# A change to a kernel

A Trainium2 kernel in raw Bass. Each change is traced through the code before it is run; then its result is given, and at the end why.

## The inputs

The reference program's inputs, by name, type and shape:

~~~text
x: float32 [64, 32, 512]
itok_B_8_3872: int32 [64]
L0_cond_log_dt: float32 [32]
L0_cond_C: float32 [32, 64, 2]
L0_cond_log_A_real: float32 [32, 64]
L0_cond_A_imag: float32 [32, 64]
L0_cond_D: float32 [32]
L0_ffn_w_gate: float32 [1376, 512]
L0_ffn_w_up: float32 [1376, 512]
L0_ffn_w_down: float32 [512, 1376]
L0_ffn_s_gate: float32 [1]
L0_ffn_s_up: float32 [1]
L0_ffn_s_down: float32 [1]
~~~

## The kernel

This version passes the check below. Parts that the changes do not touch are left out, as marked.

~~~python
from contextlib import ExitStack
import concourse.bass as bass
from concourse import mybir
P = 128
ALU = mybir.AluOpType
ACT = mybir.ActivationFunctionType
AX = mybir.AxisListType
BF16 = mybir.dt.bfloat16
F32 = mybir.dt.float32
I32 = mybir.dt.int32
I16 = mybir.dt.int16
ROUND = 1.5 * 2.0 ** 23
EPS = 1e-5
SQRT7 = 7.0 ** 0.5
LOG2E = 1.4426950408889634
LN2_HI, LN2_LO = 0.693145751953125, 1.42860677e-06
TWO_PI = (6.28125, 0.0019352436065673828, 6.3618434e-08)
HALF_PI = 1.5707963267948966
def adaln_ffn(nc, x, length, log_dt, C, log_A_real, A_imag, Dskip,
              w_gate, w_up, w_down, s_gate, s_up, s_down, out):
    B, H, L = x.shape
    N = log_A_real.shape[1]
    I = w_gate.shape[0]
    assert B * 2 == P and L == 4 * P and N * 2 == P and w_gate.shape[1] == L
    T = B * H // P
    KB = L // P
    IB = -(-I // P)
    IR = I - (IB - 1) * P
    HG = H // 2
    JB = 32
    JA = L // JB
    CH = [(0, 416), (416, 512), (928, I - 928)]
    NC = len(CH)
    IG = -(-IB // 2)
    SPLIT = 6
    IT_SPLIT = 6
    k_back = nc.dram_tensor("k_back", [H, L + P], F32, kind="Internal")
    with ExitStack() as ctx:
        def sb(name, shape, dt=F32):
            return ctx.enter_context(nc.sbuf_tensor(name, shape, dt))
        def psum(name):
            return ctx.enter_context(nc.psum_tensor(name, [P, 512], F32))
        def sem(name):
            return ctx.enter_context(nc.semaphore(name))
        gate_ps = [psum("gate_ps0"), psum("gate_ps1")]
        up_ps = [psum("up_ps0"), psum("up_ps1")]
        tr_act_ps = psum("tr_act_ps")
        tr_dve_ps = psum("tr_dve_ps")
        conv_ps = psum("conv_ps")
        down_ps = psum("down_ps")
        wt_ps = [up_ps[0], up_ps[1], gate_ps[0], gate_ps[1]]
        COPY_ACT, COPY_DVE = (0, 1, 5, 6, 7, 9, 11), (2, 3, 4, 8, 10)
        ident = sb("ident", [P, P])
        ident_bf = sb("ident_bf", [P, P], BF16)
        averaging = sb("averaging", [P, P])
        zeros = sb("zeros", [HG, P])
        round_col = sb("round_col", [P, 1])
        steps = sb("steps", [P, L])
# ... lines 59 to 88 left out
        k_sb = sb("k_sb", [3 * 32, HG, JB])
        raw = [sb("raw_gate", [P, IB, L]), sb("raw_up", [P, IB, L]), sb("raw_down", [P, KB, I])]
        w_int = [sb("int_gate", [P, IB, L], I16), sb("int_up", [P, IB, L], I16),
                 sb("int_down", [P, KB, IB * P], I16)]
        w_bits = [t[:].bitcast(BF16) for t in w_int]
        down_int = w_int[0][:].rearrange("p c k -> p (c k)").rearrange("p (k c t) -> p k c t", k=KB, c=IB)
        gate_t = sb("gate_t", [P, KB, I], BF16)
        up_t = sb("up_t", [P, KB, I], BF16)
        down_t = sb("down_t", [P, IB, L], BF16)
        wsum = sb("wsum", [P, 3, 2])
# ... lines 99 to 135 left out
        rest_loaded = sem("rest_loaded")
        w_loaded = [[sem(f"w_loaded{m}{i}") for i in range(2)] for m in range(3)]
        x_loaded = [sem(f"x_loaded{p}") for p in range(2)]
        res_loaded = [sem(f"res_loaded{p}") for p in range(2)]
# ... lines 140 to 159 left out
        w_mean_ps = sem("w_mean_ps")
        winv_ready = sem("winv_ready")
        w_rounded = [[sem(f"w_rounded{m}{i}") for i in range(2)] for m in range(3)]
        w_turned = sem("w_turned")
        w_dve_copied = sem("w_dve_copied")
        w_act_copied = sem("w_act_copied")
        down_loaded = [sem(f"down_loaded{k}") for k in range(KB)]
        down_copied = sem("down_copied")
        xt_turned = sem("xt_turned")
        xt_copied = sem("xt_copied")
        conv_done = sem("conv_done")
        y_masked = sem("y_masked")
        y_summed = sem("y_summed")
# ... lines 173 to 188 left out
        def wait(eng, s, v):
            if not isinstance(v, int) or v > 0:
                eng.wait_ge(s, v)
        def weight_part(m, i):
            if m == 2:
                return slice(None), slice(i * KB // 2, (i + 1) * KB // 2), slice(0, I)
            return slice(None), slice(0, SPLIT) if i == 0 else slice(SPLIT, IB), slice(None)
        def in_dram(t, tile, half):
            return t[:, bass.ds(2 * tile + half, 1), :].rearrange("b h s -> b (h s)")
        def half_rows(half):
            return slice(half * B, (half + 1) * B)
        LOOP0, LOOP1 = 2, T - 2
        def iterations(eng, body, last=T):
            for m in range(last + 1):
                body(m, m // 2, m % 2, m)
        def inner_blocks(k):
            m, g = k // IG, k % IG
            c0, c1 = 2 * g * P, min((2 * g + 2) * P, I)
            bank = wt_ps[k % 4][:].bitcast(I16).rearrange("p (k c) -> p k c", k=KB)
            return (gate_t, up_t)[m][:, :, c0:c1], bank[:, :, 0:c1 - c0]
        def q_bank(n):
            return tr_act_ps if isinstance(n, int) and n == 0 else tr_dve_ps
        def copies_before(c, mine):
            groups = -(-(CH[c][0] + CH[c][1]) // (2 * P))
            return max([0] + [i + 1 for i, k in enumerate(mine) if k % IG < groups])
        PAR_LOADS, REST_LOADS = 5, 5
        K_EARLY = 4
        K_PARTS = [(0, 0, K_EARLY), (0, K_EARLY, HG), (1, 0, HG)]
        block = ctx.enter_context(nc.Block())
        @block.sync
        def _(sp):
            for dst, src in (
                (par_in[:, 0], log_A_real.rearrange("(g h) n -> h g n", g=2)),
                (par_in[:, 1], A_imag.rearrange("(g h) n -> h g n", g=2)),
                (c_in[:].rearrange("h g n c -> h g (n c)"), C.rearrange("(g h) n c -> h g (n c)", g=2)),
            ):
                sp.dma_start(dst, src).then_inc(par_loaded, 16)
            def load_x(tile, p):
                for half in range(2):
                    sp.dma_start(x_in[p][half_rows(half), :], in_dram(x, tile, half)).then_inc(x_loaded[p], 16)
            def load_inner(m, w):
                full = w[0:(IB - 1) * P, :].rearrange("(c p) k -> p c k", p=P)
                sp.dma_start(raw[m][:, 0:SPLIT, :], full[:, 0:SPLIT, :]).then_inc(w_loaded[m][0], 16)
                sp.dma_start(raw[m][:, SPLIT:IB - 1, :], full[:, SPLIT:, :]).then_inc(w_loaded[m][1], 16)
                sp.dma_start(raw[m][0:IR, IB - 1, :], w[(IB - 1) * P:I, :]).then_inc(w_loaded[m][1], 16)
            load_inner(0, w_gate)
            load_inner(1, w_up)
            load_x(0, 0)
            load_x(1, 1)
            sp.wait_ge(zeros_ready, 1)
            for g in range(2):
                heads = k_back.ap()[g * HG:(g + 1) * HG]
                sp.dma_start(heads[:, L:L + P], zeros[:]).then_inc(k_zeroed, 16)
            def load_toep(tile, p):
                src = bass.AP(k_back, (2 * tile) * (L + P), [[1, P], [L + P, 2], [1, L]])
                sp.dma_start(toep[p][:], src).then_inc(toep_loaded[p], 16)
            def store_k(i):
                g, h0, h1 = K_PARTS[i]
                sp.wait_ge(k_ready, i + 1)
                dst = k_back.ap()[g * HG + h0:g * HG + h1, 0:L].rearrange("h (a b) -> a h b", b=JB)
                sp.dma_start(dst, k_sb[32 * i:32 * i + JA, h0:h1, :]).then_inc(k_stored[i], 16)
            store_k(0)
            sp.wait_ge(k_zeroed, 32)
            sp.wait_ge(k_stored[0], 16)
            load_toep(0, 0)
            load_toep(1, 1)
            down_rows = w_down.rearrange("(c p) i -> p c i", p=P)
            def load_down(i):
                s = weight_part(2, i)
                sp.dma_start(raw[2][s], down_rows[s]).then_inc(w_loaded[2][i], 16)
            load_down(0)
            store_k(1)
            store_k(2)
            load_down(1)
            sp.wait_ge(k_stored[1], 16)
            sp.wait_ge(k_stored[2], 16)
            def load_ahead(n, p):
                sp.wait_ge(xt_turned, n - 1)
                load_x(n, p)
                sp.wait_ge(conv_done, n - 1)
                load_toep(n, p)
            def turn_down(i):
                sp.wait_ge(w_rounded[2][i], 1)
                for k in range(i * KB // 2, (i + 1) * KB // 2):
                    sp.dma_start_transpose(down_int[:, k], w_int[2][:, k]).then_inc(down_loaded[k], 16)
            load_ahead(2, 0)
            sp.wait_ge(pads_ready, 3)
            def body(m, j, p, k):
                if 1 <= k < T:
                    sp.wait_ge(inter_quant, m)
                    wait(sp, it_dve_copied, m - 1)
                    sp.dma_start_transpose(it_int[:], inter_q[:]).then_inc(it_loaded, 16)
                if k == 1:
                    turn_down(0)
                if k >= 2:
                    sp.wait_ge(out_ready, m - 1)
                    for half in range(2):
                        sp.dma_start(in_dram(out, m - 2, half), o_sb[p][half_rows(half), :]).then_inc(stored[p], 16)
                if k < T - 3:
                    load_ahead(m + 3, 1 - p)
                if k is None or k < T:
                    for half in range(2):
                        sp.dma_start(x_res[p][half_rows(half), :], in_dram(x, m, half)).then_inc(res_loaded[p], 16)
                if k == 0:
                    turn_down(1)
            iterations(sp, body, T + 1)
            for p in range(2):
                sp.wait_ge(stored[p], 32 * (T // 2))
        @block.gpsimd
        def _(pool):
# ... lines 299 to 304 left out
            for m in range(2):
                nc.gpsimd.memset(raw[m][IR:P, IB - 1, :], 0.0).then_inc(pads_ready, 1)
                pool.wait_ge(pads_ready, m + 1)
            nc.gpsimd.memset(w_int[2][:, :, I:IB * P], 0).then_inc(pads_ready, 1)
            steps_done = [0]
            def step(ins):
                ins.then_inc(pool_step, 1)
                steps_done[0] += 1
                pool.wait_ge(pool_step, steps_done[0])
            def both(a):
                return a.broadcast_to([P, 2, HG])
            tt = nc.gpsimd.tensor_tensor
            pool.wait_ge(cs_inputs, 1)
# ... lines 318 to 327 left out
            for i in range(3):
                g, h0, h1 = K_PARTS[i]
                last = 32 * i + JA - 1
                pool.dma_start(d_tail[last:last + 1, h0:h1, JB - 1],
                               Dskip[g * HG + h0:g * HG + h1].rearrange("(a h) -> a h", a=1),
                               allow_slow_non_contiguous=True).then_inc(d_loaded, 16)
            pool.wait_ge(w_loaded[1][1], 32)
            for dst, src in (
                (len_i[0:B], length.rearrange("(b a) -> b a", a=1)),
# ... lines 337 to 340 left out
            ):
                pool.dma_start(dst, src).then_inc(rest_loaded, 16)
        @block.tensor
        def _(pe):
# ... lines 345 to 349 left out
            mm.then_inc(par_turned, 1)
            def mean(m):
                if m < 2:
                    pe.wait_ge(w_summed, (2, 4)[m])
                else:
                    pe.wait_ge(w_summed, 5)
                    pe.wait_ge(dve_summed, 1)
                wait(pe, winv_ready, m)
                for i in range(2):
                    mm = pe.matmul(down_ps[:, m:m + 1], averaging[:], wsum[:, m, i:i + 1],
                                   start=(i == 0), stop=(i == 1))
                mm.then_inc(w_mean_ps, 1)
            def xt(n, j, p):
                pe.wait_ge(x_loaded[p], 32 * (j + 1))
                wait(pe, xt_copied, n)
                for i in range(KB):
                    mm = pe.transpose(tr_act_ps[:, i * P:(i + 1) * P], x_in[p][:, i * P:(i + 1) * P], ident[:])
                mm.then_inc(xt_turned, 1)
            def conv(n, j, p):
                pe.wait_ge(xt_copied, n + 1)
                pe.wait_ge(toep_loaded[p], 16 * (j + 1))
                wait(pe, y_masked, n)
                for i in range(KB):
                    for half in range(2):
                        mm = pe.matmul(conv_ps[half * B:(half + 1) * B, 0:L - i * P],
                                       x_t[:, i, half * B:(half + 1) * B], toep[p][:, half, i * P:L],
                                       start=(i == 0), stop=(i == KB - 1))
                mm.then_inc(conv_done, 1)
            def qt(n):
                pe.wait_ge(y_rounded, n + 1)
                if isinstance(n, int) and n == 0:
                    pe.wait_ge(xt_copied, 2)
                if isinstance(n, int) and n == 1:
                    pe.wait_ge(k_ready, 3)
                wait(pe, q_copied, n)
                for i in range(KB):
                    mm = pe.transpose(q_bank(n)[:, i * P // 2:(i + 1) * P // 2].bitcast(BF16),
                                      y_low[:, i * P:(i + 1) * P], ident_bf[:])
                mm.then_inc(q_turned, 1)
            def copied(k):
                if k in COPY_ACT:
                    pe.wait_ge(w_act_copied, COPY_ACT.index(k) + 1)
                else:
                    pe.wait_ge(w_dve_copied, COPY_DVE.index(k) + 1)
            def turn_inner(m, g0, groups):
                for g in groups:
                    k = g0 + g
                    pe.wait_ge(w_rounded[m][0 if 2 * g + 2 <= SPLIT else 1], 1)
                    if k >= 4:
                        copied(k - 4)
                    bank = wt_ps[k % 4][:].bitcast(BF16).rearrange("p (k c) -> p k c", k=KB)
                    for c in range(2 * g, min(2 * g + 2, IB)):
                        r = P if c < IB - 1 else IR
                        o = (c - 2 * g) * P
                        for i in range(KB):
                            mm = pe.transpose(bank[:, i, o:o + r], w_bits[m][0:r, c, i * P:(i + 1) * P],
                                              ident_bf[0:r, 0:r])
                    mm.then_inc(w_turned, 1)
            def keep_clock(n):
                for _ in range(n):
                    pe.matmul(conv_ps[:], ident_bf[:], steps[:, 0:L // 2].bitcast(BF16), start=True, stop=True)
            mean(0)
            pe.wait_ge(ident_ready, 1)
            pe.wait_ge(par_copied, 1)
            turn_inner(0, 0, range(3))
            keep_clock(4)
            pe.wait_ge(tables_ready, 1)
            def k_head(i, h):
                g = K_PARTS[i][0]
                dst = tr_dve_ps[32 * i:32 * i + JA, h * JB:(h + 1) * JB]
                return pe.matmul(dst, ka[g][:, h], kb[g][:, h], start=True, stop=True)
            for h in range(K_EARLY):
                mm = k_head(0, h)
            mm.then_inc(k_summed, 1)
            mean(1)
            pe.wait_ge(tables_ready, 2)
            for h in range(HG):
                k_head(2, h)
                if h >= K_EARLY:
                    mm = k_head(1, h)
            mm.then_inc(k_summed, 1)
            xt(0, 0, 0)
            turn_inner(0, 0, range(3, IG))
            turn_inner(1, IG, range(0, 2))
            keep_clock(4)
            conv(0, 0, 0)
            xt(1, 0, 1)
            turn_inner(1, IG, range(2, IG))
            qt(0)
            def products(m, p, c, k):
                c0, cn = CH[c]
                bank = (NC * p + c) % 2
                pe.wait_ge(q_copied, m + 1)
                if k == 0:
                    wait(pe, w_dve_copied, copies_before(c, COPY_DVE))
                    pe.wait_ge(w_act_copied, copies_before(c, COPY_ACT))
                wait(pe, relu_done, NC * m + c - 1)
                wait(pe, inter_ready, NC * m + c - 1)
                for i in range(KB):
                    pe.matmul(gate_ps[bank][:, 0:cn], q_t[p][:, i, :], gate_t[:, i, c0:c0 + cn],
                              start=(i == 0), stop=(i == KB - 1))
                    mm = pe.matmul(up_ps[bank][:, 0:cn], q_t[p][:, i, :], up_t[:, i, c0:c0 + cn],
                                   start=(i == 0), stop=(i == KB - 1))
                mm.then_inc(gu_done, 1)
            def turn_last():
                pe.wait_ge(y_masked, T)
                keep_clock(8)
                pe.wait_ge(last_quant, 1)
                pe.wait_ge(xt_copied, T)
                for c in range(IT_SPLIT):
                    mm = pe.transpose(tr_act_ps[:, c * P // 2:(c + 1) * P // 2].bitcast(BF16),
                                      inter_q[:, c * P:(c + 1) * P].bitcast(BF16), ident_bf[:])
                mm.then_inc(it_turned, 1)
                pe.wait_ge(inter_quant, T)
                pe.wait_ge(q_copied, T)
                for c in range(IT_SPLIT, IB):
                    r = P if c < IB - 1 else IR
                    o = (c - IT_SPLIT) * P // 2
                    mm = pe.transpose(tr_dve_ps[0:r, o:o + P // 2].bitcast(BF16),
                                      inter_q[:, c * P:c * P + r].bitcast(BF16), ident_bf[:])
                mm.then_inc(it_turned, 1)
            def down(m, k):
                if k == T:
                    pe.wait_ge(it_act_copied, 1)
                else:
                    pe.wait_ge(it_dve_copied, m)
                if k == 1:
                    pe.wait_ge(down_copied, KB)
                wait(pe, out_ready, m - 1)
                for c in range(IB):
                    if c == IT_SPLIT and k == T:
                        pe.wait_ge(it_dve_copied, m)
                    r = P if c < IB - 1 else IR
                    mm = pe.matmul(down_ps[:], i_t[0:r, c, :], down_t[0:r, c, :],
                                   start=(c == 0), stop=(c == IB - 1))
                mm.then_inc(down_done, 1)
            def body(m, j, p, k):
                if k < T:
                    products(m, p, 0, k)
                    if k == 0:
                        conv(1, 0, 1)
                        mean(2)
                    products(m, p, 1, k)
                    if k < T - 2:
                        xt(m + 2, j + 1, p)
                    products(m, p, 2, k)
                if k == T:
                    turn_last()
                if k >= 2:
                    down(m, k)
                if k == 0:
                    conv(2, 1, 0)
                if k < T - 1:
                    qt(m + 1)
                if 1 <= k < T - 2:
                    conv(m + 2, j + 1, p)
                if k == 1:
                    down(m, k)
            iterations(pe, body)
        @block.scalar
        def _(act):
            def weight_sum(m, i):
                act.wait_ge(w_loaded[m][i], 16 if m == 2 or i == 0 else 32)
                nc.scalar.activation(w_bits[m][weight_part(m, i)], raw[m][weight_part(m, i)], ACT.Abs,
                                     accum_out=wsum[:, m, i:i + 1]).then_inc(w_summed, 1)
            def weight_round(m, i):
                act.wait_ge(winv_ready, m + 1)
                cut = weight_part(m, i)
                nc.scalar.activation(w_int[m][cut], raw[m][cut], ACT.Copy,
                                     scale=winv[:, m:m + 1]).then_inc(w_rounded[m][i], 1)
            def weight_copy(k):
                act.wait_ge(w_turned, k + 1)
                dst, src = inner_blocks(k)
                nc.scalar.activation(dst, src, ACT.Sign).then_inc(w_act_copied, 1)
            def xt_copy(n):
                act.wait_ge(xt_turned, n + 1)
                nc.scalar.copy(x_t[:].rearrange("p k t -> p (k t)"), tr_act_ps[:]).then_inc(xt_copied, 1)
            def y_sum(n, p):
                act.wait_ge(y_masked, n + 1)
                wait(act, q_turned, n)
                nc.scalar.activation(y_r[:], y[:], ACT.Abs, accum_out=ysum[p][:]).then_inc(y_summed, 1)
            def y_round(n):
                act.wait_ge(yscale_ready, n + 1)
                nc.scalar.activation(y_r[:], y[:], ACT.Identity, bias=round_col[:],
                                     scale=yscale[:]).then_inc(y_rounded, 1)
            for g in range(2):
                act.dma_start(ldt_in[:, g:g + 1],
                              log_dt[g * HG:(g + 1) * HG].rearrange("(h a) -> h a", a=1)).then_inc(par_loaded, 16)
            act.wait_ge(dve_consts, 1)
            nc.scalar.activation(warm[:], round_col[:], ACT.Abs)
            act.wait_ge(pads_ready, 2)
            weight_sum(0, 0)
            weight_sum(0, 1)
            weight_round(0, 0)
            weight_sum(1, 0)
            weight_sum(1, 1)
            weight_copy(0)
            weight_copy(1)
            xt_copy(0)
            weight_round(1, 1)
            weight_copy(5)
            weight_copy(6)
            weight_copy(7)
            xt_copy(1)
            y_sum(0, 0)
            weight_copy(9)
            y_round(0)
            weight_copy(11)
            weight_sum(2, 0)
            def body(m, j, p, k):
                def relu_square(c):
                    cn = CH[c][1]
                    bank = (NC * p + c) % 2
                    act.wait_ge(gu_done, NC * m + c + 1)
                    wait(act, inter_ready, NC * m + c - 1)
                    nc.scalar.activation(g2[bank][:, 0:cn], gate_ps[bank][:, 0:cn], ACT.Relu,
                                         scale=gu_scale[p][:, 0:1]).then_inc(relu_done, 1)
                    act.wait_ge(relu_done, NC * m + c + 1)
                    nc.scalar.activation(g2[bank][:, 0:cn], g2[bank][:, 0:cn],
                                         ACT.Square).then_inc(g2_ready, 1)
                if k is None or k < T:
                    act.wait_ge(yscale_ready, m + 1)
                    relu_square(0)
                if 1 <= k < T - 1:
                    y_sum(m + 1, 1 - p)
                if k == T:
                    act.wait_ge(it_turned, 1)
                    act.wait_ge(down_done, T - 1)
                    nc.scalar.copy(i_t[:, 0:IT_SPLIT, :].rearrange("p c t -> p (c t)"),
                                   tr_act_ps[:, 0:IT_SPLIT * P // 2].bitcast(I16)).then_inc(it_act_copied, 1)
                if k < T:
                    relu_square(1)
                if k == 0:
                    xt_copy(2)
                    y_sum(1, 1)
                elif k < T - 1:
                    y_round(m + 1)
                if k < T:
                    relu_square(2)
                if k == 0:
                    y_round(1)
                    weight_round(2, 0)
                elif k < T - 2:
                    xt_copy(m + 2)
            iterations(act, body)
        @block.vector
        def _(dve):
            v = nc.vector
            count = [0]
            def mark(ins):
                ins.then_inc(dve_step, 1)
                count[0] += 1
                return count[0]
            def after(n):
                dve.wait_ge(dve_step, n)
            def step(ins):
                after(mark(ins))
            v.memset(f[:, 0, :, 0], 1.0)
            v.memset(f[:, 1, :, 0], 0.0)
            v.memset(round_col[:], ROUND)
            v.memset(inter_q[:, I:IB * P], 0)
            v.memset(averaging[:], 1.0 / (I * L)).then_inc(dve_consts, 1)
            v.memset(zeros[:], 0.0).then_inc(zeros_ready, 1)
# ... lines 613 to 624 left out
            FACT = [1.0]
# ... lines 626 to 737 left out
            def times(re, im, pairs, heads, n, scalars):
                gr, gi = (c.broadcast_to([P, 2, heads, n]) for c in scalars)
                a, b = (t[:, :, 0:heads * n].rearrange("p c (h j) -> p c h j", h=heads) for t in (re, im))
                v.tensor_tensor(a, pairs, gr, ALU.mult)
                after(mark(v.tensor_tensor(b, pairs, gi, ALU.mult)))
                return a, b
            def double(k, n, heads):
                a, b = times(by_re, by_im, f[:, :, 0:heads, 1:n + 1], heads, n,
                             [f[:, c:c + 1, 0:heads, k:k + 1] for c in range(2)])
                v.tensor_tensor(f[:, 0, 0:heads, k + 1:k + n + 1], a[:, 0], b[:, 1], ALU.subtract)
                step(v.tensor_tensor(f[:, 1, 0:heads, k + 1:k + n + 1], a[:, 1], b[:, 0], ALU.add))
            def weight_mean(m, step):
                dve.wait_ge(w_mean_ps, m + 1)
                v.tensor_copy(wscale[:, m:m + 1], down_ps[:, m:m + 1])
                step(v.tensor_scalar(weps[:, m:m + 1], down_ps[:, m:m + 1], EPS, None, ALU.add))
                v.reciprocal(winv[:, m:m + 1], weps[:, m:m + 1]).then_inc(winv_ready, 1)
            k = 1
            while k < JB:
                double(k, k, 2 * HG if k < JA else HG)
                k *= 2
            weight_mean(0, step)
            dve.wait_ge(cs_ready, 1)
            by_csr, by_csi = times(by_re, by_im, f[:, :, HG:2 * HG, 0:JA], HG, JA,
                                   [cs[:, c:c + 1].rearrange("p c (h a) -> p c h a", a=1) for c in range(2)])
            def table_b(g):
                rows_g = slice(g * N, (g + 1) * N)
                v.tensor_copy(kb[g][0:N], f[rows_g, 0, 0:HG, 0:JB])
                step(v.tensor_copy(kb[g][N:P], f[rows_g, 1, 0:HG, 0:JB]))
            def table_a(g):
                rows_g = slice(g * N, (g + 1) * N)
                v.tensor_tensor(ka[g][0:N, :, ::-1], by_csr[rows_g, 0], by_csi[rows_g, 1], ALU.subtract)
                v.scalar_tensor_tensor(out=ka[g][N:P, :, ::-1], in0=by_csi[rows_g, 0], scalar=-1.0,
                                       in1=by_csr[rows_g, 1], op0=ALU.mult, op1=ALU.subtract).then_inc(tables_ready, 1)
            def weight_copy(k):
                dve.wait_ge(w_turned, k + 1)
                dst, src = inner_blocks(k)
                v.tensor_scalar(dst, src, -1.0, 1.0, ALU.max, ALU.min).then_inc(w_dve_copied, 1)
            def weight_round(m, i):
                cut = weight_part(m, i)
                v.tensor_scalar(w_int[m][cut], raw[m][cut], winv[:, m:m + 1], None,
                                ALU.mult).then_inc(w_rounded[m][i], 1)
            def down_copy(k):
                dve.wait_ge(down_loaded[k], 16)
                v.tensor_scalar(down_t[:, :, k * P:(k + 1) * P], down_int[:, k], -1.0, 1.0,
                                ALU.max, ALU.min).then_inc(down_copied, 1)
            def y_mask(n):
                dve.wait_ge(conv_done, n + 1)
                v.scalar_tensor_tensor(out=y[:], in0=steps[:], scalar=lens[:], in1=conv_ps[:, ::-1],
                                       op0=ALU.is_lt, op1=ALU.mult).then_inc(y_masked, 1)
            def y_scale(n, p, step):
                dve.wait_ge(y_summed, n + 1)
                v.tensor_scalar(beta[p][:], ysum[p][:], 1.0 / L, None, ALU.mult)
                step(v.tensor_scalar(ybe[:], ysum[p][:], 1.0 / L, EPS, ALU.mult, ALU.add))
                step(v.reciprocal(yinv[:], ybe[:]))
                v.tensor_scalar(gu_scale[p][:], wscale[:, 0:2], beta[p][:], None, ALU.mult)
                v.tensor_scalar(yscale[:], yinv[:], SQRT7, None, ALU.mult).then_inc(yscale_ready, 1)
            def q_copy(n, p):
                dve.wait_ge(q_turned, n + 1)
                v.tensor_scalar(q_t[p][:].rearrange("p k t -> p (k t)"), q_bank(n)[:, 0:L // 2].bitcast(I16),
                                -8.0, 7.0, ALU.max, ALU.min).then_inc(q_copied, 1)
            def k_copy(i):
                g, h0, h1 = K_PARTS[i]
                dve.wait_ge(k_summed, min(i, 1) + 1)
                rows_i = slice(32 * i, 32 * i + JA)
                bank = tr_dve_ps[rows_i, :].rearrange("a (h b) -> a h b", b=JB)
                v.tensor_tensor(k_sb[rows_i, h0:h1, :], bank[:, h0:h1, ::-1], d_tail[rows_i, h0:h1, :],
                                ALU.add).then_inc(k_ready, 1)
            table_b(0)
            table_a(0)
            table_b(1)
            dve.wait_ge(d_loaded, 48)
            k_copy(0)
            table_a(1)
            dve.wait_ge(winv_ready, 1)
            weight_round(0, 1)
            weight_copy(2)
            weight_mean(1, step)
            dve.wait_ge(winv_ready, 2)
            weight_round(1, 0)
            weight_copy(3)
            weight_copy(4)
            k_copy(1)
            k_copy(2)
            dve.wait_ge(rest_loaded, 16 * REST_LOADS)
            v.tensor_copy(lens[:], len_i[:])
            step(v.tensor_tensor(wscale[:, 0:2], wscale[:, 0:2], scl[:, 0:2], ALU.mult))
            y_mask(0)
            weight_copy(8)
            y_scale(0, 0, step)
            weight_copy(10)
            q_copy(0, 0)
            dve.wait_ge(w_loaded[2][1], 16)
            v.tensor_reduce(wsum[:, 2, 1:2], raw[2][weight_part(2, 1)], AX.XY, ALU.add,
                            apply_absolute_value=True).then_inc(dve_summed, 1)
            STEPS = 6
            BEFORE = [count[0]]
            def body(m, j, p, k):
                done = [0]
                def step(ins):
                    ins.then_inc(dve_step, 1)
                    done[0] += 1
                    dve.wait_ge(dve_step, BEFORE[0] + done[0] if k is not None
                                else BEFORE[0] + STEPS * (m - LOOP0) + done[0])
                def gated(c):
                    c0, cn = CH[c]
                    bank = (NC * p + c) % 2
                    dve.wait_ge(g2_ready, NC * m + c + 1)
                    v.scalar_tensor_tensor(out=inter[:, c0:c0 + cn], in0=up_ps[bank][:, 0:cn],
                                           scalar=gu_scale[p][:, 1:2], in1=g2[bank][:, 0:cn],
                                           op0=ALU.mult, op1=ALU.mult).then_inc(inter_ready, 1)
                    dve.wait_ge(inter_ready, NC * m + c + 1)
                    return v.tensor_reduce(imax[:, c:c + 1], inter[:, c0:c0 + cn], AX.X, ALU.max,
                                           apply_absolute_value=True)
                if k is None or 1 <= k < T:
                    dve.wait_ge(inter_quant, m)
                if k is None or k < T:
                    gated(0)
                if 1 <= k < T - 1:
                    y_scale(m + 1, 1 - p, step)
                if k == 0:
                    y_mask(1)
                    weight_mean(2, step)
                    dve.wait_ge(winv_ready, 3)
                    v.scalar_tensor_tensor(out=wscale_dn[:], in0=wscale[:, 2:3], scalar=1.0 / 127.0,
                                           in1=scl[:, 2:3], op0=ALU.mult, op1=ALU.mult)
                    weight_round(2, 1)
                if 1 <= k < T:
                    dve.wait_ge(it_loaded, 16 * m)
                    wait(dve, down_done, m - 1)
                    v.tensor_copy(i_t[:], it_int[:]).then_inc(it_dve_copied, 1)
                if k == T:
                    dve.wait_ge(it_turned, 2)
                    dve.wait_ge(down_done, T - 1)
                    nb = IB - 1 - IT_SPLIT
                    v.tensor_copy(i_t[:, IT_SPLIT:IB - 1, :].rearrange("p c t -> p (c t)"),
                                  tr_dve_ps[:, 0:nb * P // 2].bitcast(I16))
                    v.tensor_copy(i_t[0:IR, IB - 1, :], tr_dve_ps[0:IR, nb * P // 2:(nb + 1) * P // 2].bitcast(I16)
                                  ).then_inc(it_dve_copied, 1)
                if k < T:
                    gated(1)
                if k == 0:
                    y_scale(1, 1, step)
                if k == 1:
                    down_copy(2)
                    down_copy(3)
                if k < T:
                    step(gated(2))
                if k is None or k < T - 1:
                    q_copy(m + 1, 1 - p)
                if k is None or k < T:
                    step(v.tensor_reduce(gamma[:], imax[:], AX.X, ALU.max))
                    v.tensor_scalar(oscale[p][:], gamma[:], wscale_dn[:], None, ALU.mult)
                    step(v.tensor_scalar(gam127[:], gamma[:], EPS, 1.0 / 127.0, ALU.add, ALU.mult))
                    step(v.reciprocal(iscale[:], gam127[:]))
# ... lines 892 to 895 left out
                    else:
                        dve.wait_ge(it_loaded, 16 * (T - 1))
                        for cut, ready in ((slice(0, IT_SPLIT * P), last_quant), (slice(IT_SPLIT * P, I), inter_quant)):
                            v.tensor_scalar(inter_q[:, cut], inter[:, cut], iscale[:], None,
                                            ALU.mult).then_inc(ready, 1)
                if k == 1:
                    down_copy(0)
                    down_copy(1)
                    y_mask(3)
                if k is None or k >= 1:
                    dve.wait_ge(down_done, m)
                    before = (m - 1) // 2 if k is not None else (j - 1 + p)
                    dve.wait_ge(res_loaded[1 - p], 32 * (before + 1))
                    if k is None or before > 0:
                        dve.wait_ge(stored[1 - p], 32 * before)
                    v.scalar_tensor_tensor(out=o_sb[1 - p][:], in0=down_ps[:], scalar=oscale[1 - p][:],
                                           in1=x_res[1 - p][:], op0=ALU.mult, op1=ALU.add).then_inc(out_ready, 1)
                if k < T - 2 and k != 1:
                    y_mask(m + 2)
                if k is not None:
                    BEFORE[0] += done[0]
                else:
# ... lines 918 to 921 left out
_INS = ['x', 'itok_B_8_3872', 'L0_cond_log_dt', 'L0_cond_C', 'L0_cond_log_A_real', 'L0_cond_A_imag', 'L0_cond_D',
        'L0_ffn_w_gate', 'L0_ffn_w_up', 'L0_ffn_w_down', 'L0_ffn_s_gate', 'L0_ffn_s_up', 'L0_ffn_s_down']
_OUTS = [((64, 32, 512), 'float32')]
def kernel(**inputs):
# ... lines 926 to 931 left out
    for name in _INS:
        a = _np.ascontiguousarray(inputs[name])
        arrays[f"in_{name}_dram"] = a
        args.append(nc.dram_tensor(f"in_{name}_dram", a.shape, _mybir.dt.from_np(a.dtype), kind="ExternalInput").ap())
    for i, (shape, dtype) in enumerate(_OUTS):
        dt = _mybir.dt.from_np(_np.dtype(dtype))
        args.append(nc.dram_tensor(f"out_{i}_dram", shape, dt, kind="ExternalOutput").ap())
# ... lines 939 to 942 left out
~~~

## The check

Each version is built for the chip and then run in the instruction-level simulator with its race detector on. The run must end, and the outputs must be finite and agree with the reference within bounds. A version can fail by a data race, a semaphore race, a deadlock, NaN or inf, wrong values, a read of memory that it has not written, or a refusal by the build. The simulator fills memory that was never written with NaN and refuses most reads of bytes that still belong to an earlier tile.

## Change 1, to the kernel above

~~~diff
--- before.py
+++ after.py
@@ -49,7 +49,7 @@
         conv_ps = psum("conv_ps")
         down_ps = psum("down_ps")
         wt_ps = [up_ps[0], up_ps[1], gate_ps[0], gate_ps[1]]
-        COPY_ACT, COPY_DVE = (0, 1, 5, 6, 7, 9, 11), (2, 3, 4, 8, 10)
+        COPY_ACT, COPY_DVE = (2, 4, 5, 9, 11), (0, 1, 3, 6, 7, 8, 10)
         ident = sb("ident", [P, P])
         ident_bf = sb("ident_bf", [P, P], BF16)
         averaging = sb("averaging", [P, P])
@@ -163,7 +163,7 @@
         w_turned = sem("w_turned")
         w_dve_copied = sem("w_dve_copied")
         w_act_copied = sem("w_act_copied")
-        down_loaded = [sem(f"down_loaded{k}") for k in range(KB)]
+        down_loaded = [sem(f"down_loaded{i}") for i in range(2)]
         down_copied = sem("down_copied")
         xt_turned = sem("xt_turned")
         xt_copied = sem("xt_copied")
@@ -229,8 +229,8 @@
             def load_inner(m, w):
                 full = w[0:(IB - 1) * P, :].rearrange("(c p) k -> p c k", p=P)
                 sp.dma_start(raw[m][:, 0:SPLIT, :], full[:, 0:SPLIT, :]).then_inc(w_loaded[m][0], 16)
+                sp.dma_start(raw[m][0:IR, IB - 1, :], w[(IB - 1) * P:I, :]).then_inc(w_loaded[m][1], 16)
                 sp.dma_start(raw[m][:, SPLIT:IB - 1, :], full[:, SPLIT:, :]).then_inc(w_loaded[m][1], 16)
-                sp.dma_start(raw[m][0:IR, IB - 1, :], w[(IB - 1) * P:I, :]).then_inc(w_loaded[m][1], 16)
             load_inner(0, w_gate)
             load_inner(1, w_up)
             load_x(0, 0)
@@ -269,17 +269,18 @@
                 load_toep(n, p)
             def turn_down(i):
                 sp.wait_ge(w_rounded[2][i], 1)
-                for k in range(i * KB // 2, (i + 1) * KB // 2):
-                    sp.dma_start_transpose(down_int[:, k], w_int[2][:, k]).then_inc(down_loaded[k], 16)
+                ks = slice(i * KB // 2, (i + 1) * KB // 2)
+                sp.dma_start_transpose(down_int[:, ks].rearrange("p k c t -> p (k c) t"),
+                                       w_int[2][:, ks].rearrange("p k i -> p (k i)")).then_inc(down_loaded[i], 16)
             load_ahead(2, 0)
             sp.wait_ge(pads_ready, 3)
             def body(m, j, p, k):
+                if k == 1:
+                    turn_down(0)
                 if 1 <= k < T:
                     sp.wait_ge(inter_quant, m)
                     wait(sp, it_dve_copied, m - 1)
                     sp.dma_start_transpose(it_int[:], inter_q[:]).then_inc(it_loaded, 16)
-                if k == 1:
-                    turn_down(0)
                 if k >= 2:
                     sp.wait_ge(out_ready, m - 1)
                     for half in range(2):
@@ -409,10 +410,10 @@
                 for _ in range(n):
                     pe.matmul(conv_ps[:], ident_bf[:], steps[:, 0:L // 2].bitcast(BF16), start=True, stop=True)
             mean(0)
+            mean(1)
             pe.wait_ge(ident_ready, 1)
             pe.wait_ge(par_copied, 1)
-            turn_inner(0, 0, range(3))
-            keep_clock(4)
+            keep_clock(3)
             pe.wait_ge(tables_ready, 1)
             def k_head(i, h):
                 g = K_PARTS[i][0]
@@ -421,7 +422,7 @@
             for h in range(K_EARLY):
                 mm = k_head(0, h)
             mm.then_inc(k_summed, 1)
-            mean(1)
+            turn_inner(0, 0, range(3))
             pe.wait_ge(tables_ready, 2)
             for h in range(HG):
                 k_head(2, h)
@@ -430,11 +431,11 @@
             mm.then_inc(k_summed, 1)
             xt(0, 0, 0)
             turn_inner(0, 0, range(3, IG))
-            turn_inner(1, IG, range(0, 2))
+            turn_inner(1, IG, range(0, 3))
             keep_clock(4)
             conv(0, 0, 0)
             xt(1, 0, 1)
-            turn_inner(1, IG, range(2, IG))
+            turn_inner(1, IG, range(3, IG))
             qt(0)
             def products(m, p, c, k):
                 c0, cn = CH[c]
@@ -474,7 +475,7 @@
                 else:
                     pe.wait_ge(it_dve_copied, m)
                 if k == 1:
-                    pe.wait_ge(down_copied, KB)
+                    pe.wait_ge(down_copied, 2)
                 wait(pe, out_ready, m - 1)
                 for c in range(IB):
                     if c == IT_SPLIT and k == T:
@@ -488,8 +489,9 @@
                     products(m, p, 0, k)
                     if k == 0:
                         conv(1, 0, 1)
+                    products(m, p, 1, k)
+                    if k == 0:
                         mean(2)
-                    products(m, p, 1, k)
                     if k < T - 2:
                         xt(m + 2, j + 1, p)
                     products(m, p, 2, k)
@@ -497,11 +499,9 @@
                     turn_last()
                 if k >= 2:
                     down(m, k)
-                if k == 0:
-                    conv(2, 1, 0)
                 if k < T - 1:
                     qt(m + 1)
-                if 1 <= k < T - 2:
+                if k < T - 2:
                     conv(m + 2, j + 1, p)
                 if k == 1:
                     down(m, k)
@@ -540,22 +540,20 @@
             act.wait_ge(pads_ready, 2)
             weight_sum(0, 0)
             weight_sum(0, 1)
-            weight_round(0, 0)
             weight_sum(1, 0)
             weight_sum(1, 1)
-            weight_copy(0)
-            weight_copy(1)
+            weight_round(0, 0)
+            weight_round(0, 1)
+            weight_copy(2)
             xt_copy(0)
+            weight_copy(4)
+            weight_copy(5)
             weight_round(1, 1)
-            weight_copy(5)
-            weight_copy(6)
-            weight_copy(7)
+            y_sum(0, 0)
             xt_copy(1)
-            y_sum(0, 0)
+            y_round(0)
             weight_copy(9)
-            y_round(0)
             weight_copy(11)
-            weight_sum(2, 0)
             def body(m, j, p, k):
                 def relu_square(c):
                     cn = CH[c][1]
@@ -570,7 +568,9 @@
                 if k is None or k < T:
                     act.wait_ge(yscale_ready, m + 1)
                     relu_square(0)
-                if 1 <= k < T - 1:
+                if k == 0:
+                    weight_sum(2, 1)
+                if k < T - 1:
                     y_sum(m + 1, 1 - p)
                 if k == T:
                     act.wait_ge(it_turned, 1)
@@ -579,15 +579,13 @@
                                    tr_act_ps[:, 0:IT_SPLIT * P // 2].bitcast(I16)).then_inc(it_act_copied, 1)
                 if k < T:
                     relu_square(1)
+                if k < T - 1:
+                    y_round(m + 1)
                 if k == 0:
                     xt_copy(2)
-                    y_sum(1, 1)
-                elif k < T - 1:
-                    y_round(m + 1)
                 if k < T:
                     relu_square(2)
                 if k == 0:
-                    y_round(1)
                     weight_round(2, 0)
                 elif k < T - 2:
                     xt_copy(m + 2)
@@ -755,7 +753,8 @@
             while k < JB:
                 double(k, k, 2 * HG if k < JA else HG)
                 k *= 2
-            weight_mean(0, step)
+                if k == 16:
+                    weight_mean(0, step)
             dve.wait_ge(cs_ready, 1)
             by_csr, by_csi = times(by_re, by_im, f[:, :, HG:2 * HG, 0:JA], HG, JA,
                                    [cs[:, c:c + 1].rearrange("p c (h a) -> p c h a", a=1) for c in range(2)])
@@ -776,10 +775,11 @@
                 cut = weight_part(m, i)
                 v.tensor_scalar(w_int[m][cut], raw[m][cut], winv[:, m:m + 1], None,
                                 ALU.mult).then_inc(w_rounded[m][i], 1)
-            def down_copy(k):
-                dve.wait_ge(down_loaded[k], 16)
-                v.tensor_scalar(down_t[:, :, k * P:(k + 1) * P], down_int[:, k], -1.0, 1.0,
-                                ALU.max, ALU.min).then_inc(down_copied, 1)
+            def down_copy(i):
+                dve.wait_ge(down_loaded[i], 16)
+                ks = slice(i * KB // 2, (i + 1) * KB // 2)
+                dst = down_t[:, :, i * L // 2:(i + 1) * L // 2].rearrange("p c (k t) -> p k c t", k=KB // 2)
+                v.tensor_scalar(dst, down_int[:, ks], -1.0, 1.0, ALU.max, ALU.min).then_inc(down_copied, 1)
             def y_mask(n):
                 dve.wait_ge(conv_done, n + 1)
                 v.scalar_tensor_tensor(out=y[:], in0=steps[:], scalar=lens[:], in1=conv_ps[:, ::-1],
@@ -804,30 +804,30 @@
                                 ALU.add).then_inc(k_ready, 1)
             table_b(0)
             table_a(0)
+            weight_mean(1, step)
             table_b(1)
             dve.wait_ge(d_loaded, 48)
             k_copy(0)
             table_a(1)
-            dve.wait_ge(winv_ready, 1)
-            weight_round(0, 1)
-            weight_copy(2)
-            weight_mean(1, step)
+            weight_copy(0)
+            weight_copy(1)
             dve.wait_ge(winv_ready, 2)
             weight_round(1, 0)
             weight_copy(3)
-            weight_copy(4)
-            k_copy(1)
-            k_copy(2)
+            weight_copy(6)
+            weight_copy(7)
+            weight_copy(8)
             dve.wait_ge(rest_loaded, 16 * REST_LOADS)
             v.tensor_copy(lens[:], len_i[:])
             step(v.tensor_tensor(wscale[:, 0:2], wscale[:, 0:2], scl[:, 0:2], ALU.mult))
+            k_copy(1)
+            k_copy(2)
             y_mask(0)
-            weight_copy(8)
             y_scale(0, 0, step)
             weight_copy(10)
             q_copy(0, 0)
-            dve.wait_ge(w_loaded[2][1], 16)
-            v.tensor_reduce(wsum[:, 2, 1:2], raw[2][weight_part(2, 1)], AX.XY, ALU.add,
+            dve.wait_ge(w_loaded[2][0], 16)
+            v.tensor_reduce(wsum[:, 2, 0:1], raw[2][weight_part(2, 0)], AX.XY, ALU.add,
                             apply_absolute_value=True).then_inc(dve_summed, 1)
             STEPS = 6
             BEFORE = [count[0]]
@@ -852,19 +852,24 @@
                     dve.wait_ge(inter_quant, m)
                 if k is None or k < T:
                     gated(0)
-                if 1 <= k < T - 1:
-                    y_scale(m + 1, 1 - p, step)
                 if k == 0:
                     y_mask(1)
                     weight_mean(2, step)
                     dve.wait_ge(winv_ready, 3)
                     v.scalar_tensor_tensor(out=wscale_dn[:], in0=wscale[:, 2:3], scalar=1.0 / 127.0,
                                            in1=scl[:, 2:3], op0=ALU.mult, op1=ALU.mult)
-                    weight_round(2, 1)
+                    y_scale(1, 1, step)
+                if k == 1:
+                    y_scale(2, 0, step)
+                    down_copy(1)
                 if 1 <= k < T:
                     dve.wait_ge(it_loaded, 16 * m)
                     wait(dve, down_done, m - 1)
                     v.tensor_copy(i_t[:], it_int[:]).then_inc(it_dve_copied, 1)
+                if k == 1:
+                    down_copy(0)
+                if 2 <= k < T - 1:
+                    y_scale(m + 1, 1 - p, step)
                 if k == T:
                     dve.wait_ge(it_turned, 2)
                     dve.wait_ge(down_done, T - 1)
@@ -876,13 +881,11 @@
                 if k < T:
                     gated(1)
                 if k == 0:
-                    y_scale(1, 1, step)
-                if k == 1:
-                    down_copy(2)
-                    down_copy(3)
+                    q_copy(1, 1)
+                    weight_round(2, 1)
                 if k < T:
                     step(gated(2))
-                if k is None or k < T - 1:
+                if 1 <= k < T - 1:
                     q_copy(m + 1, 1 - p)
                 if k is None or k < T:
                     step(v.tensor_reduce(gamma[:], imax[:], AX.X, ALU.max))
@@ -899,8 +902,6 @@
                             v.tensor_scalar(inter_q[:, cut], inter[:, cut], iscale[:], None,
                                             ALU.mult).then_inc(ready, 1)
                 if k == 1:
-                    down_copy(0)
-                    down_copy(1)
                     y_mask(3)
                 if k is None or k >= 1:
                     dve.wait_ge(down_done, m)
~~~

### Trace

1. Hunks in order.
 - COPY_ACT/COPY_DVE become (2,4,5,9,11) and (0,1,3,6,7,8,10): the readers of `wt_ps` banks.
 - `down_loaded` goes to two semaphores, and `turn_down` to two merged transposes, moved ahead of the `it_int` transpose at k=1.
 - `load_inner` swaps two loads on `w_loaded[m][1]`.
 - PE: `mean(1)` early (`down_ps`), `keep_clock(3)`, `turn_inner(0,..3)` after the early `k_head`, `turn_inner(1)` split 3/3, `down_copied` target 2, `mean(2)` after `products(m, p, 1, k)`, `conv(2)` after `qt(1)`.
 - ACT: sums, rounds, copies and `y_sum(0,0)` reordered; `weight_sum(2, 0)` removed and `weight_sum(2, 1)` put after `relu_square(0)`; `y_round` earlier.
 - DVE: `weight_mean(0)` inside the doubling, `weight_mean(1)` earlier, copies and `k_copy` reordered, reduction now on part (2,0), merged `down_copy`, `y_scale`/`q_copy` moved.

2. Shapes. B=64, H=32, L=512 give T=16 and KB=4. The copy lists hold blocks 0 to 11, so IG=6. Block k sits in `wt_ps[k % 4]`: 0 up0, 1 up1, 2 gate0, 3 gate1. The last tenants are 8 (up0, DVE), 9 (up1, ACT), 10 (gate0, DVE) and 11 (gate1, ACT).

3. Does the early `mean(1)` deadlock? It waits `w_summed` 4 and `winv_ready` 1. ACT runs all four sums before any round, and DVE runs `weight_mean(0)` when k reaches 16, after `mean(0)`. The loop does hit k=16 (1,2,4,8,16). Column 0 has been read by the time the reciprocal increments `winv_ready`. Neither producer's printed lines depend on a later PE line.

4. Does the turning chain progress? Turns 0,1,2 wait `w_rounded[0][0]`. DVE reaches copies 0 and 1 after `k_copy(0)` and `table_a(1)`. Turn 3 needs ACT round (0,1). Turn 4 needs DVE 1, turn 5 DVE 2, turn 6 ACT 1 (block 2), turn 7 DVE 3 (block 3), turn 8 ACT 2 (block 4). ACT does 2, `xt_copy(0)`, 4, 5; DVE does 3, 6, 7, 8. Turn 9 needs ACT 3 and round (1,1), turn 10 DVE 4, turn 11 DVE 5. Each is produced by an instruction whose own wait is already met. ACT's `y_sum(0,0)` needs `y_masked` 1, which needs `conv(0)`, issued after turn 8. The start-up order runs through.

5. Is the weight scratch safe? `weight_sum` writes `w_bits`, and rounds overwrite it. DVE round (1,0) waits `winv_ready` 2, after `w_summed` 4. Round (2,1) on DVE waits `winv_ready` 3, and `mean(2)` waits `w_summed` 5, which is now ACT's sum (2,1). Both columns of `wsum[:,2]` have a writer: DVE column 0, ACT column 1. Correct.

6. Down path. `turn_down(1)` waits `w_rounded[2][1]`, issued after `q_copy(1,1)`. That needs `qt(1)`, which needs `y_rounded` 2 and so `yscale_ready` 2, from DVE `y_scale(1,1)` after `weight_mean(2)`. `mean(2)` follows products c=1, which wait for no c=0 result. `products` c=2 needs `relu_done` 1 and `inter_ready` 1, both from c=0. No cycle appears. The two `down_copy` increments match the target 2, and the halves cover k 0..1 and 2..3. The swapped loads still total 32.

7. First product, m=0, c=0, bank 0. `copies_before(0, ...)`: groups = ceil(416/256) = 2. DVE's last block with k%6<2 is 7, index 4, so wait 5. ACT has none, so `pe.wait_ge(w_act_copied, 0)`, a wait met at once. It needs no ACT block for its weights: blocks 0,1,6,7 are all DVE. It overwrites gate0 and up0, last read by DVE copies 10 and 8. `pe.wait_ge(q_copied, m + 1)` waits for `q_copy(0, 0)`, issued behind both copies; the Trainium skill's TensorE page gives VectorE a strict FIFO queue. Bank 0 is ordered.

8. Second product, m=0, c=1, bank = (0+1)%2 = 1, writing `gate_ps[1][:, 0:512]` and `up_ps[1]`. Their previous readers are ACT `weight_copy(11)` and `weight_copy(9)`. Groups = ceil(928/256) = 4. In COPY_ACT the last block with k%6<4 is 9 (3), index 3, so the wait is `w_act_copied` ≥ 4. Block 11 has 11%6=5 and its copy is the fifth increment. Does anything else cover it?
 - `wait(pe, relu_done, 0)` and `wait(pe, inter_ready, 0)` are skipped.
 - `q_copied` ≥ 1 leads back through `qt(0)` to `y_rounded` 1; ACT issues `y_round(0)`, then `weight_copy(9)`, then `weight_copy(11)`. It precedes the copy.
 - `conv(1, 0, 1)` in between waits `xt_copied` 2, `toep_loaded[1]` 16 and `y_masked` 1. `xt_copy(1)` also precedes both copies on ACT, and `y_mask(0)` and the SP load depend on nothing after them.
 - `w_dve_copied` ≥ 6 is DVE block 8, unrelated to copy 11.
 
9. Was there an order before? Yes: `mean(2)` stood ahead of `products(m, p, 1, k)` and waited `w_summed` 5, incremented by `weight_sum(2, 0)`, issued on ACT right behind `weight_copy(11)`. The change moves `mean(2)` behind the c=1 product and the fifth sum behind `relu_square(0)`. The wait that covered gate1 is gone from its place.

10. So PE's write of `gate_ps[1]`, with `start` on the first matmul, and ACT's read of the same bank in `weight_copy(11)` have no path between them. The PSUM page of the Trainium skill says the hardware does not arbitrate a TensorE write against a ScalarE read of one bank and quadrant. PE has the c=0 product and `conv(1)` to run first, so the values may come out right in time, but elapsed time is no order for a race detector.

11. Remaining places. `y_mask(1)` overwrites `y` after `gated(0)`, whose `g2_ready` 1 follows `y_round(0)` on ACT. `y_mask(2)` follows `q_copy(1)`, hence `y_rounded` 2. `y_scale(2, 0)` rewrites `gu_scale[0]` after tile 0's gates finished. `conv(2)` waits `y_masked` 2 and `xt_copied` 3. `keep_clock(3)` reads `steps`, whose writer is left out, so that is not judged.

12. Weighing. No deadlock or value error was found. The one fault is the unordered pair on `gate_ps[1]` at tile 0, chunk 1, present in the dependency structure whatever the timing. The forecast is a data race reported between ACT's read in `weight_copy(11)` and the PE matmul.

Verdict before the run: it fails with a data race (chance of passing: 6 in 100).

### Result

The version failed with a data race.

~~~text
PsumBankConflict: PSUM bank conflict (core 0): PE WRITE(gate_ps1) and the earlier Activation READ(gate_ps1) both use PSUM bank 1, partitions 0-31, and nothing orders them: the earlier instruction is Activation instruction #19 and engine PE is only synchronized with Activation instructions through #18.
Prior Instruction I-1661 : ACT Activation wait:S[w_turned]>=12 out=[dt.bfloat16@up_t_set+1280:[[5504, 128], [1376, 4], [1, 96]]] in=[dt.int16@gate_ps1_set:[[1024, 128], [256, 4], [1, 96]], 0, 1, 0] func=ActivationFunctionType.Sign  update:S[w_act_copied]++1
Current Instruction I-540 :  PE Matmult wait:S[w_act_copied]>=4 out=[dt.float32@gate_ps1_set:[[512, 128], [1, 512]]] in=[dt.bfloat16@gate_t_set+416:[[5504, 128], [1, 512]], dt.bfloat16@q_t0_set:[[512, 128], [1, 128]]] start_tensor_calc=True stop_tensor_calc=False tile_size=(128, 128) tile_position=(0, 0) 
~~~

## Trying a fix

Step 8 of the trace found this fault. PE's matmul I-540 on `gate_ps1` waits `w_act_copied` >= 4, while ACT's Sign copy I-1661, `weight_copy(11)`, is the fifth increment, so PE is synchronized only through Activation #18, not #19. Chunk 1 must wait for all five.

~~~diff
--- before.py
+++ after.py
@@ -444,5 +444,5 @@
                 if k == 0:
                     wait(pe, w_dve_copied, copies_before(c, COPY_DVE))
-                    pe.wait_ge(w_act_copied, copies_before(c, COPY_ACT))
+                    wait(pe, w_act_copied, len(COPY_ACT) if c else copies_before(c, COPY_ACT))
                 wait(pe, relu_done, NC * m + c - 1)
                 wait(pe, inter_ready, NC * m + c - 1)
~~~

The wait for 5 orders both bank 1 matmuls of chunk 1 behind copies 9 and 11; chunk 0 stays ordered by `q_copied` behind DVE copies 8 and 10. Copy 11 needs only turn 11, issued before `qt(0)`, and ACT reaches it before `relu_square(0)`, so no cycle arises. The remaining risk is a second fault that the early stop hid, in the moved down path or the merged transposes; the printed waits there appear complete. Chance of passing: 85 in 100.

The patched version passed the check.

The run confirms that with all five ACT copies counted the check reports no conflict and no further fault; the patched version was not run on a chip. The patch cures the fault: the chunk 1 product can no longer overlap `weight_copy(11)`, an overlap that bank 1 never allowed, and change 1 stays whole. `copies_before` still counts operands alone: chunk 0's DVE wait of 5 leaves copies 8 and 10 to `q_copied`, so bank readers could be counted there as well.

## Why change 1 failed

The rule that decides the case comes from the message and the Trainium skill's PSUM page: a TensorE write and a ScalarE read of one bank and quadrant must be ordered. `copies_before` gives an order for the blocks whose weights a chunk reads, and none for the last reader of the bank it writes.

The kernel had that gap before the change too. `mean(2)`, waiting for the sum issued behind `weight_copy(11)`, protected the chunk 1 product.

A chip does not arbitrate the two accesses. If they overlap, `PSUM_COLLISION` is raised and the read can return wrong data, and the overwrite can reach block 11 before it is copied. How often that happens was not measured.

The trace in hindsight. Steps 8 and 9 decided it and hold: the copy counts in the one, the lost wait in front of the chunk 1 product in the other. The pass of the patched version shows, for this check, no deadlock and no fault in the start-up order or the moved down path. It also reports nothing against `keep_clock(3)` reading `steps`, which step 11 left unjudged because the writer is left out.

To carry over. When a wait placed for another purpose (here `mean(2)` on `w_summed`) is moved, recount what still orders the next PSUM overwrite. A count that covers the operands a matmul reads need not cover the last readers of the bank it writes.
